# A change to a kernel

A Trainium2 kernel in raw Bass. Each change is traced through the code before it is run; then its result is given, and at the end why.

## The kernel

This version passes the check below. Parts that the changes do not touch are left out, as marked.

~~~python
from contextlib import ExitStack
import concourse.bass as bass
from concourse import mybir
from concourse.alu_op_type import AluOpType as ALU
F32 = mybir.dt.float32
F32R = mybir.dt.float32r
I32 = mybir.dt.int32
ACT = mybir.ActivationFunctionType
AX = mybir.AxisListType
P = 128
HEADS = 16
EPS = 1e-5
def graph_block_program(nc, x, xT, adj, adjT, wqT, wkT, wvT, woT, router_w, router_b, expert_w,
                        gamma, beta, out):
    B, N, D = x.shape
    E = router_w.shape[2]
    C = D // P
# ... lines 18 to 24 stand in the diff
    conv_dram = nc.dram_tensor("conv_scratch", (P, B, D), F32, kind="Internal").ap()
    with ExitStack() as ctx:
        def sem(name):
            return ctx.enter_context(nc.semaphore(name))
        expert_of = ctx.enter_context(nc.sbuf_tensor("expert_of", [1, B], I32))
        moments = ctx.enter_context(nc.sbuf_tensor("moments", [P, E * 2 * D], F32))
        ident = ctx.enter_context(nc.sbuf_tensor("ident", [P, P], F32))
        constants = ctx.enter_context(nc.sbuf_tensor("constants", [P, 2], F32))
        ones, minus_half = constants[:, 0:1], constants[:, 1:2]
        bank = [ctx.enter_context(nc.psum_tensor(f"bank{i}", [P, 512], F32)) for i in range(8)]
        ps_heads = bank[0:4]
        ps_a, ps_b, ps_c, ps_small = bank[4:8]
        p1 = ExitStack()
        def sb(name, shape, dt=F32):
            return p1.enter_context(nc.sbuf_tensor(name, shape, dt))
# ... lines 40 to 51 stand in the diff
        oT_hi = sb("oT_hi", [P, C, P], F32R)
        oT_lo = sb("oT_lo", [P, C, P], F32R)
        x1 = sb("x1", [P, 2, D])
        yT_hi = sb("yT_hi", [P, 2, C, P], F32R)
# ... lines 56 to 62 stand in the diff
        row_sum = sb("row_sum", [P, 2, HEADS])
        inv_sum = sb("inv_sum", [P, HEADS])
        norm = sb("norm", [P, 10])
        stats, mean_var, var_eps, rstd = norm[:, 0:6], norm[:, 6:8], norm[:, 8:9], norm[:, 9:10]
        sums = sb("sums", [P, C])
        router = sb("router", [1, 4 * E + 3])
        rb, logits, ranked, rank = (router[:, i * E:(i + 1) * E] for i in range(4))
        top, best, neg_best = (router[:, i:i + 1] for i in range(4 * E, 4 * E + 3))
        ld_w = [sem(f"ld_w{i}") for i in range(4)]
        ld_const = sem("ld_const")
        ld_expert = sem("ld_expert")
        moments_cleared = sem("moments_cleared")
        st_expert = sem("st_expert")
# ... lines 76 to 86 stand in the diff
        x_split = sem("x_split")
        x_rounded = sem("x_rounded")
        moments_added = sem("moments_added")
        rstd_made = sem("rstd_made")
        scores_done = sem("scores_done")
        qk_done = sem("qk_done")
        v_done = sem("v_done")
        turned = sem("turned")
        pv_done = sem("pv_done")
        proj_done = sem("proj_done")
        y_done = sem("y_done")
        router_done = sem("router_done")
        conv_done = sem("conv_done")
        qk_copied = sem("qk_copied")
        v_copied = sem("v_copied")
        probT_copied = sem("probT_copied")
        exp_done = sem("exp_done")
        oT_rounded = sem("oT_rounded")
        y_rounded = sem("y_rounded")
        conv_copied = sem("conv_copied")
        squared = sem("squared")
        w_rounded = sem("w_rounded")
        w_split = sem("w_split")
        biased = sem("biased")
        max_found = sem("max_found")
        max_doubled = sem("max_doubled")
        abs_found = sem("abs_found")
        sum_inverted = sem("sum_inverted")
        zero_rows_out = sem("zero_rows_out")
        normalised = sem("normalised")
        oT_split = sem("oT_split")
        residual_added = sem("residual_added")
        stats_taken = sem("stats_taken")
        stats_passed = sem("stats_passed")
        stats_joined = sem("stats_joined")
        var_ready = sem("var_ready")
        x1_ready = sem("x1_ready")
        sums_copied = sem("sums_copied")
        y_split = sem("y_split")
        expert_rounded = sem("expert_rounded")
        expert_split = sem("expert_split")
        logits_made = sem("logits_made")
        top_found = sem("top_found")
        ranked_made = sem("ranked_made")
# ... lines 131 to 152 stand in the diff
        READY = 4 + E
        phase_one = ExitStack()
        block = phase_one.enter_context(nc.Block())
        @block.sync
        def _(sp):
            def load_xT(pair):
                wait(sp, x_split, pair)
                sp.dma_start(xT_in[:, :, :], xT[:, bass.ds(pair, 1), :].rearrange(
                    "p g (c n) -> p (g c) n", c=C)).then_inc(ld_xT, 16)
# ... lines 162 to 174 stand in the diff
                    wait(sp, x1_ready, b + 1)
                    par = pv_mod(u, -3, 2)
                    sp.dma_start(x1_dram[:, bass.ds(b, 1), :].rearrange("p b d -> p (b d)"),
                                 x1[:, par, :]).then_inc(st_x1[par], 16)
# ... lines 179 to 201 stand in the diff
                    e = sp.value_load(expert_of[0:1, bass.ds(b, 1)], min_val=0, max_val=E - 1)
                    if isinstance(b, int) and b == 0:
                        sp.wait_ge(st_expert, 32 * E)
                    wait(sp, conv_done, b)
                    sp.dma_start(expert_hi[:, :, :].bitcast(F32), expert_hi_dram[bass.ds(e, 1), :, :, :].rearrange(
# ... lines 207 to 220 stand in the diff
                        sp.wait_ge(expert_split, e)
                        sp.dma_start(expert_hi_dram[e - 1, :, :, :],
                                     expert_hi[:, :, :].bitcast(F32)).then_inc(st_expert, 16)
                        sp.dma_start(expert_lo_dram[e - 1, :, :, :],
                                     expert_lo[:, :, :].bitcast(F32)).then_inc(st_expert, 16)
                    if e < E:
                        sp.dma_start(moments[:, 0:C * D], expert_w[:, e * C * D:(e + 1) * C * D]
                                     ).then_inc(ld_expert, 16)
# ... lines 229 to 239 stand in the diff
                pool.memset(rank[:, e:e + 1], float(E - e)).then_inc(pool_ready, 1)
            pool.wait_ge(pool_zeroed, 1)
# ... lines 242 to 257 stand in the diff
                    if isinstance(b, int) and b == 0:
                        pool.wait_ge(moments_cleared, 1)
                    wait(pool, squared, b + 1)
# ... lines 261 to 272 stand in the diff
                                       ALU.pow).then_inc(rstd_made, 1)
            run_slots(pool, slot, -4)
        @block.tensor
        def _(pe):
            def mm(dst, lhsT, rhs, start, stop):
                return pe.matmul(dst, lhsT, rhs, start=start, stop=stop)
            def mm3(dst, lhs, rhs):
                n = len(lhs)
                for i, ((lh, ll), (rh, rl)) in enumerate(zip(lhs, rhs)):
                    mm(dst, lh, rh, i == 0, False)
                    mm(dst, lh, rl, False, False)
                    last = mm(dst, ll, rh, False, i == n - 1)
# ... lines 285 to 318 stand in the diff
                        return
                    if c == 0:
                        wait(pe, normalised, b + 1)
                        if live(t):
                            wait(pe, biased, HPC * (t + 1))
                        wait(pe, probT_copied, C * b)
                    for h in range(HPC):
                        last = pe.transpose(ps_heads[c][:, h * P:(h + 1) * P],
                                            prob[:, pv_mod(u, -1, 2), HPC * c + h, :], ident[:, :])
                    last.then_inc(turned, 1)
                def times_v(c):
                    b = t - 1
                    if not live(b):
                        return
                    if c == 0:
                        wait(pe, v_copied, b + 1)
                        wait(pe, y_split, b - 1)
                    wait(pe, probT_copied, C * b + c + 1)
                    for h in range(HPC):
                        col = (HPC * c + h) * HD
                        last = mm(ps_c[HD * h:HD * h + HD, c * P:(c + 1) * P],
                                  v[:, pv_mod(u, -1, 4), col:col + HD], probT[:, HPC * c + h, :], True, True)
# ... lines 341 to 364 stand in the diff
                turn(1)
                turn(2)
                turn(3)
                b = t - 3
# ... lines 369 to 375 stand in the diff
                        wait(pe, y_split, b)
                    wait(pe, expert_known, b)
# ... lines 378 to 392 stand in the diff
                        [(w_hi["o"][:, j, :], w_lo["o"][:, j, :]) for j in range(C)]).then_inc(proj_done, 1)
                b, y2 = t - 4, u % 2
                if live(b):
                    if live(t + 2):
                        wait(pe, v_copied, t + 3)
                    else:
                        wait(pe, squared, b)
                    wait(pe, ld_hi, (b + 1) * 16)
                    for c in range(C):
                        mm(ps_a[:, :], yT_hi[:, y2, c, :], expert_hi[:, c, :], c == 0, False)
                        mm(ps_a[:, :], yT_lo[:, y2, c, :], expert_hi[:, c, :], False, False)
                    wait(pe, ld_lo, (b + 1) * 16)
                    for c in range(C):
                        last = mm(ps_a[:, :], yT_hi[:, y2, c, :], expert_lo[:, c, :], False, c == C - 1)
                    last.then_inc(conv_done, 1)
                b = t - 3
                if live(b):
                    if isinstance(b, int) and b == 0:
                        pe.wait_ge(ld_const, 32)
                    wait(pe, y_split, b + 1)
                    for c in range(C):
                        last = mm(ps_small[0:1, P + 2:P + 2 + E], sums[:, c:c + 1],
                                  rw[:, c, :], c == 0, c == C - 1)
# ... lines 416 to 433 stand in the diff
                        wait(act, turned, C * (t - 1) + c + 1)
                        wait(act, pv_done, t - 1)
                        act.activation(probT[:, HPC * c:HPC * (c + 1), :].rearrange("p h n -> p (h n)"),
                                       ps_heads[c][:, :], ACT.Copy).then_inc(probT_copied, 1)
                def exps(b, par2, h0, h1):
                    if live(b):
                        for h in range(h0, h1):
                            last = act.activation(prob[:, par2, h, :], prob[:, par2, h, :], ACT.Exp,
                                                  bias=neg_max2[:, par2, h:h + 1], scale=2.0,
                                                  accum_out=row_sum[:, par2, h:h + 1])
                        if h1 == HEADS:
                            last.then_inc(exp_done, 1)
                b = t - 2
                if live(b):
                    wait(act, pv_done, b + 1)
                    wait(act, proj_done, b)
# ... lines 450 to 457 stand in the diff
                    act.activation(v[:, pv_mod(u, 2, 4), :], ps_a[:, :], ACT.Copy).then_inc(v_copied, 1)
                for c in range(C):
                    copy_turned(c)
                b = t - 3
                if live(b):
                    y2 = pv_mod(u, -3, 2)
                    wait(act, y_done, b + 1)
                    wait(act, conv_done, b - 1)
                    act.activation(yT_hi[:, y2, 0:C - 1, :], ps_c[:, 0:(C - 1) * Y].rearrange(
                        "p (c n) -> p c n", c=C - 1)[:, :, 0:P], ACT.Copy)
                    act.activation(yT_hi[:, y2, C - 1, :], ps_small[:, 0:P], ACT.Copy).then_inc(y_rounded, 1)
                if live(t):
                    wait(act, abs_found, t + 1)
                    wait(act, max_doubled, t + 1)
# ... lines 472 to 485 stand in the diff
                dve.wait_ge(ld_w[i], 16)
                stage = prob[:, i % 2, :, :].rearrange("p h m -> p (h m)")
                hi = w_hi[k][:, :, :].rearrange("p c d -> p (c d)")
                dve.tensor_copy(hi, stage).then_inc(w_rounded, 1)
                dve.wait_ge(w_rounded, i + 1)
                dve.tensor_tensor(w_lo[k][:, :, :].rearrange("p c d -> p (c d)"), stage,
                                  hi.bitcast(F32), ALU.subtract).then_inc(w_split, 1)
            dve.wait_ge(w_split, 4)
            dve.wait_ge(pool_ready, READY)
            dve.wait_ge(ld_const, 32)
            def split_expert(e):
                dve.wait_ge(ld_expert, 16 * (e + 1))
                if e:
                    dve.wait_ge(st_expert, 32 * e)
                hi = expert_hi[:, :, :].rearrange("p c d -> p (c d)")
                dve.tensor_copy(hi, moments[:, 0:C * D]).then_inc(expert_rounded, 1)
                dve.wait_ge(expert_rounded, e + 1)
                dve.tensor_tensor(expert_lo[:, :, :].rearrange("p c d -> p (c d)"), moments[:, 0:C * D],
                                  hi.bitcast(F32), ALU.subtract).then_inc(expert_split, 1)
# ... lines 505 to 513 stand in the diff
                    wait(dve, proj_done, b)
                    dve.tensor_tensor(oT_lo[:, :, :].rearrange("p c n -> p (c n)"), ps_c[:, :],
                                      oT_hi[:, :, :].rearrange("p c n -> p (c n)").bitcast(F32),
# ... lines 517 to 530 stand in the diff
                    p2 = pv_mod(u, -1, 2)
                    wait(dve, exp_done, b + 1)
                    dve.reciprocal(inv_sum[:, :], row_sum[:, p2, :]).then_inc(sum_inverted, 1)
                    wait(dve, sum_inverted, b + 1)
                    dve.scalar_tensor_tensor(out=inv_sum[:, :], in0=abs_max[:, p2, :], scalar=0.0,
                                             in1=inv_sum[:, :], op0=ALU.not_equal,
                                             op1=ALU.mult).then_inc(zero_rows_out, 1)
                    wait(dve, zero_rows_out, b + 1)
                    dve.tensor_tensor(prob[:, p2, :, :], prob[:, p2, :, :],
                                      inv_sum[:, :].unsqueeze(2).to_broadcast([P, HEADS, P]),
                                      ALU.mult).then_inc(normalised, 1)
                if live(t):
                    wait(dve, biased, HPC * (t + 1))
                    dve.tensor_reduce(neg_max2[:, u % 2, :], prob[:, u % 2, :, :], AX.X, ALU.max,
                                      negate=True).then_inc(max_found, 1)
                    wait(dve, max_found, t + 1)
                    dve.tensor_scalar(neg_max2[:, u % 2, :], neg_max2[:, u % 2, :], 2.0, None,
                                      ALU.mult).then_inc(max_doubled, 1)
                    dve.tensor_reduce(abs_max[:, u % 2, :], prob[:, u % 2, :, :], AX.X, ALU.max,
                                      apply_absolute_value=True).then_inc(abs_found, 1)
                if isinstance(t, int) and -1 <= t <= E - 2:
                    split_expert(t + 1)
                b = t - 3
                if live(b):
                    y2 = pv_mod(u, -3, 2)
                    wait(dve, y_rounded, b + 1)
                    wide = ps_c[:, 0:(C - 1) * Y].rearrange("p (c n) -> p c n", c=C - 1)
                    dve.tensor_copy(sums[:, 0:C - 1], wide[:, :, P])
                    dve.tensor_copy(sums[:, C - 1:C], ps_small[:, P:Y]).then_inc(sums_copied, 1)
                    dve.tensor_tensor(yT_lo[:, y2, 0:C - 1, :], wide[:, :, 0:P],
                                      yT_hi[:, y2, 0:C - 1, :].bitcast(F32), ALU.subtract)
                    dve.tensor_tensor(yT_lo[:, y2, C - 1, :], ps_small[:, 0:P],
                                      yT_hi[:, y2, C - 1, :].bitcast(F32), ALU.subtract).then_inc(y_split, 1)
                b = t - 2
# ... lines 565 to 575 stand in the diff
                    wait(dve, stats_taken, b + 1)
                    dve.sem_inc(stats_passed)
                    dve.bn_aggr(mean_var[:, :], stats[:, :]).then_inc(stats_joined, 1)
                    wait(dve, stats_joined, b + 1)
                    dve.tensor_scalar(var_eps[:, :], mean_var[:, 1:2], EPS, None,
                                      ALU.add).then_inc(var_ready, 1)
                    wait(dve, rstd_made, b + 1)
                    dve.tensor_scalar(x1[:, p2, :], x1[:, p2, :], mean_var[:, 0:1], rstd[:, :],
                                      ALU.subtract, ALU.mult).then_inc(x1_ready, 1)
                b = t - 3
                if live(b):
                    wait(dve, router_done, b + 1)
                    dve.tensor_tensor(logits[:, :], ps_small[0:1, P + 2:P + 2 + E], rb[:, :],
                                      ALU.add).then_inc(logits_made, 1)
                    wait(dve, logits_made, b + 1)
                    dve.tensor_reduce(top[:, :], logits[:, :], AX.X, ALU.max).then_inc(top_found, 1)
                    wait(dve, top_found, b + 1)
                    dve.scalar_tensor_tensor(out=ranked[:, :], in0=logits[:, :], scalar=top[:, :],
# ... lines 594 to 601 left out
                    dve.tensor_scalar(expert_of[:, bass.ds(b, 1)], neg_best[:, :], float(E), None,
                                      ALU.add).then_inc(expert_known, 1)
            run_slots(dve, slot, -2)
# ... lines 605 to 607 left out
def phase_two(nc, ctx, v):
    (B, D, E, C, N) = (v[k] for k in ("B", "D", "E", "C", "N"))
# ... lines 610 to 613 left out
    moments, bank = v["moments"], v["bank"]
    G = 4
    NG = B // G
    RING = 8 if NG % 8 == 0 and NG > 8 else 4
# ... lines 618 to 620 left out
    assert NG % RING == 0 and NG > RING and G == 4
    def sb(name, shape, dt=F32):
        return ctx.enter_context(nc.sbuf_tensor(name, shape, dt))
    def sem(name):
        return ctx.enter_context(nc.semaphore(name))
# ... lines 626 to 633 left out
    number = sb("number", [1, B])
    is_expert = sb("is_expert", [1, E, B])
# ... lines 636 to 638 left out
    conv_in = sb("conv_in", [P, RING, G, D])
    x1_in = sb("x1_in", [P, RING, G, D])
# ... lines 641 to 668 left out
    def run_graphs(eng, graph, lag):
        for s in range(RING * G):
            graph(0, s, lambda n: 0 <= n < B)
        with eng.Fori(1, NG // RING, 1) as k:
            for s in range(RING * G):
                graph(k, s, lambda n: True)
        for s in range(lag):
            graph(NG // RING, s, lambda n: 0 <= n < B)
    def run_groups(eng, group, lag):
        for r in range(RING):
            group(0, r, lambda g: 0 <= g < NG)
        with eng.Fori(1, NG // RING, 1) as k:
# ... lines 681 to 684 left out
    def place(s, lag):
        at = (s - lag) % (RING * G)
        return at // G, at % G
    def wait_scaled(eng, g, j):
        if j < ACT_GRAPHS:
            eng.wait_ge(act_scaled, g * ACT_GRAPHS + j + 1)
        else:
            eng.wait_ge(dve_scaled, g * (G - ACT_GRAPHS) + j - ACT_GRAPHS + 1)
    block = ctx.enter_context(nc.Block())
    @block.sync
    def _(sp):
        sp.dma_start(gamma_t[:, :], v["gamma"].rearrange("p e c -> p (e c)")).then_inc(ld_bn, 16)
        sp.dma_start(beta_t[:, :], v["beta"].rearrange("p e c -> p (e c)")).then_inc(ld_bn, 16)
        def group(k, r, live):
            g = k * RING + r
            if live(g):
                if not isinstance(k, int) or k > 0:
                    sp.wait_ge(st_g[r], k * 16)
                sp.dma_start(conv_in[:, r, :, :], conv_dram[:, bass.ds(g * G, G), :]).then_inc(ld_g[r], 16)
                sp.dma_start(x1_in[:, r, :, :], x1_dram[:, bass.ds(g * G, G), :]).then_inc(ld_g[r], 16)
            if live(g - STORE_LAG):
                b, r2 = g - STORE_LAG, (r - STORE_LAG) % RING
                sp.wait_ge(finished, (b + 1) * G)
                sp.dma_start(out[bass.ds(b * G, G), :, :].rearrange("b n d -> n b d"),
                             x1_in[:, r2, :, :]).then_inc(st_g[r2], 16)
        run_groups(sp, group, STORE_LAG)
        for r in range(RING):
            sp.wait_ge(st_g[r], 16 * (NG // RING))
    @block.tensor
    def _(pe):
        for kind in range(2):
            for e in range(E):
                for j in range(C):
                    at = (e * 2 + kind) * D + j * P
                    pe.matmul(bank[kind][:, e * C + j:e * C + j + 1], moments[:, at:at + P], ones[:, :],
                              start=True, stop=True)
        pe.wait_ge(counted, 1)
        pe.matmul(bank[2][:, 0:E], ones[0:1, :].to_broadcast([1, P]), graphs[:, :], start=True,
                  stop=True).then_inc(summed, 1)
        pe.wait_ge(columns_ready, 1)
        def graph(k, s, live):
            n, (r, j) = k * (RING * G) + s, place(s, 0)
            if live(n):
# ... lines 728 to 731 left out
                for c in range(C):
                    last = pe.transpose(ps_turned[j][:, c * P:(c + 1) * P],
                                        conv_in[:, r, j, c * P:(c + 1) * P], ident[:, :])
                last.then_inc(turned, 1)
            m, (_, j) = n - 1, place(s, 1)
            if live(m):
# ... lines 738 to 740 left out
                for c in range(C):
                    last = pe.transpose(ps_back[j][:, c * P:(c + 1) * P], bnT[:, j, c, :], ident[:, :])
                last.then_inc(turned_back, 1)
        run_graphs(pe, graph, 1)
    @block.gpsimd
    def _(pool):
        pool.wait_ge(var_known, 1)
        pool.tensor_tensor(inv_std_t[:, :, :], var_t[:, :, :], minus_half[:, :].unsqueeze(2).to_broadcast(
            [P, E, C]), ALU.pow).then_inc(inverted, 1)
        def group(k, r, live):
# ... lines 751 to 754 left out
            pool.tensor_tensor(rstd[:, r % 4, :], var_eps[:, r % 2, :], minus_half[:, :].to_broadcast([P, G]),
# ... lines 756 to 758 left out
    def _(act):
        act.wait_ge(columns_ready, 1)
        def graph(k, s, live):
            n, (r, j) = k * (RING * G) + s, place(s, 0)
            if live(n) and j < ACT_GRAPHS:
# ... lines 764 to 766 left out
                e = act.value_load(expert_of[0:1, bass.ds(n, 1)], min_val=0, max_val=E - 1)
                for c in range(C):
                    column = bass.ds(e * C + c, 1)
                    last = act.activation(bnT[:, j, c, :], ps_turned[j][:, c * P:(c + 1) * P], ACT.Identity,
                                          bias=shift_t[:, column], scale=scale_t[:, column])
                last.then_inc(act_scaled, 1)
# ... lines 773 to 780 left out
    def _(dve):
# ... lines 782 to 788 left out
        per_node = inv_nodes[:, :].unsqueeze(2).to_broadcast([P, E, C])
# ... lines 790 to 794 left out
        step(dve.tensor_scalar(nodes[:, :], bank[2][:, 0:E], float(N), 1.0, ALU.mult, ALU.max))
# ... lines 796 to 802 left out
        step(dve.tensor_tensor(var_t[:, :, :], var_t[:, :, :], mean_sq_t[:, :, :], ALU.subtract))
# ... lines 804 to 807 left out
        dve.tensor_tensor(wide(shift_t), wide(beta_t), mean_t[:, :, :],
                          ALU.subtract).then_inc(columns_ready, 1)
# ... lines 810 to 816 left out
        def graph(k, s, live):
            n, (r, j) = k * (RING * G) + s, place(s, 0)
            if live(n) and j >= ACT_GRAPHS:
# ... lines 820 to 822 left out
                e = dve.value_load(expert_of[0:1, bass.ds(n, 1)], min_val=0, max_val=E - 1)
                for c in range(C):
                    column = bass.ds(e * C + c, 1)
                    last = dve.tensor_scalar(bnT[:, j, c, :], ps_turned[j][:, c * P:(c + 1) * P],
                                             scale_t[:, column], shift_t[:, column], ALU.mult, ALU.add)
                last.then_inc(dve_scaled, 1)
            m, (r, j) = n - JOIN_LAG, place(s, JOIN_LAG)
            g = k * RING + (s - JOIN_LAG) // G
            if live(m):
# ... lines 832 to 836 left out
                if j == G - 1:
                    dve.wait_ge(stats_taken, m + 1)
                    dve.sem_inc(dve_passed)
                    for i in range(G):
                        last = dve.bn_aggr(mean_var[:, r % 2, i, :], stats[:, i, :])
                    last.then_inc(stats_joined, 1)
# ... lines 843 to 849 left out
def kernel(x, adj, L0_gnn_Wq, L0_gnn_Wk, L0_gnn_Wv, L0_gnn_Wo, L1_gnn_router_w, L1_gnn_router_b,
# ... lines 851 to 854 left out
    x, adj = np.asarray(x), np.asarray(adj)
    B, N, D = x.shape
    E = L1_gnn_bn_gamma.shape[0]
    C = D // P
    def weight(w):
        w = np.asarray(w).T.reshape(C, P, D)
        return w.transpose(1, 0, 2).reshape(P, C * D)
    arrays = {
        "x": x,
        "xT": x.reshape(B // 2, 2 * N, C, P).transpose(3, 0, 2, 1).reshape(P, B // 2, C * 2 * N),
        "adj": adj,
        "adjT": adj.transpose(2, 0, 1),
# ... lines 867 to 870 left out
        "expert_w": np.asarray(L1_gnn_expert_w).reshape(E, C, P, D).transpose(2, 0, 1, 3).reshape(P, E * C * D),
# ... lines 872 to 877 left out
    out = nc.dram_tensor("out", (B, N, D), F32, kind="ExternalOutput").ap()
# ... lines 879 to 881 left out
~~~

## The check

Each version is built for the chip and then run in the instruction-level simulator with its race detector on. The run must end, and the outputs must be finite and agree with the reference within bounds. A version can fail by a data race, a semaphore race, a deadlock, NaN or inf, wrong values, a read of memory that it has not written, or a refusal by the build. The simulator fills memory that was never written with NaN and refuses most reads of bytes that still belong to an earlier tile.

## Change 1, to the kernel above

~~~diff
--- before.py
+++ after.py
@@ -18,7 +18,7 @@
     HPC = HEADS // C
     HD = D // HEADS
     HALF_SCALE = 0.5 * float(D) ** -0.5
-    assert N == P and HD == 32 and B % 4 == 0 and B >= 20
+    assert N == P and HD == 32 and C == 4 and B % 8 == 0 and B >= 32
     x1_dram = nc.dram_tensor("x1_scratch", (P, B, D), F32, kind="Internal").ap()
     expert_hi_dram = nc.dram_tensor("expert_hi_scratch", (E, P, C, D), F32, kind="Internal").ap()
     expert_lo_dram = nc.dram_tensor("expert_lo_scratch", (E, P, C, D), F32, kind="Internal").ap()
@@ -40,12 +40,12 @@
         w_hi = {k: sb(f"w{k}_hi", [P, C, D], F32R) for k in "qkvo"}
         w_lo = {k: sb(f"w{k}_lo", [P, C, D], F32R) for k in "qkvo"}
         xT_in = sb("xT_in", [P, C, 2 * P])
-        xT_hi = sb("xT_hi", [P, 2, C, 2 * P], F32R)
-        xT_lo = sb("xT_lo", [P, 2, C, 2 * P], F32R)
-        x_in = sb("x_in", [P, 2, D])
-        adj_in = sb("adj_in", [P, 2, 2, P])
-        adjT_in = sb("adjT_in", [P, 2, 2, P + 1])
-        qk = sb("qk", [P, 2, C, 2, 2 * P])
+        xT_hi = sb("xT_hi", [P, 2, C, 4 * P], F32R)
+        xT_lo = sb("xT_lo", [P, 2, C, 4 * P], F32R)
+        x_in = sb("x_in", [P, D])
+        adj_in = sb("adj_in", [P, 2, P])
+        adjT_in = sb("adjT_in", [P, 2, P + 1])
+        qk = sb("qk", [P, 4, C, 2, P])
         v = sb("v", [P, 4, D])
         prob = sb("prob", [P, 2, HEADS, P])
         probT = sb("probT", [P, HEADS, P])
@@ -56,7 +56,7 @@
         yT_lo = sb("yT_lo", [P, 2, C, P], F32R)
         expert_hi = sb("expert_hi", [P, C, D], F32R)
         expert_lo = sb("expert_lo", [P, C, D], F32R)
-        conv = sb("conv", [P, 2, 2, D])
+        conv = sb("conv", [P, 2, D])
         rw = sb("rw", [P, C, E])
         neg_max2 = sb("neg_max2", [P, 2, HEADS])
         abs_max = sb("abs_max", [P, 2, HEADS])
@@ -76,11 +76,11 @@
         ld_hi = sem("ld_hi")
         ld_lo = sem("ld_lo")
         ld_xT = sem("ld_xT")
-        ld_x = [sem("ld_x0"), sem("ld_x1")]
+        ld_x = sem("ld_x")
         ld_adj = [sem("ld_adj0"), sem("ld_adj1")]
         ld_adjT = [sem("ld_adjT0"), sem("ld_adjT1")]
         st_x1 = [sem("st_x1_0"), sem("st_x1_1")]
-        st_conv = [sem("st_conv0"), sem("st_conv1")]
+        st_conv = sem("st_conv")
         pool_zeroed = sem("pool_zeroed")
         pool_ready = sem("pool_ready")
         pool_passed = sem("pool_passed")
@@ -131,22 +131,25 @@
         best_found = sem("best_found")
         best_negated = sem("best_negated")
         expert_known = sem("expert_known")
-        SLOT_LOOP_START, SLOT_LOOP_END, SLOT_END = 8, B - 8, B + 5
+        SLOT_LOOP_START, SLOT_LOOP_END, SLOT_END = 8, B - 16, B + 5
         def run_slots(eng, slot, first):
             for t in range(first, SLOT_LOOP_START):
-                slot(t // 4, t % 4, lambda b: 0 <= b < B)
-            with eng.Fori(SLOT_LOOP_START // 4, SLOT_LOOP_END // 4, 1) as i:
-                for u in range(4):
-                    slot(i, u, lambda b: True)
+                slot(t // 4, t % 4, t // 4 % 2, lambda b: 0 <= b < B)
+            with eng.Fori(SLOT_LOOP_START // 8, SLOT_LOOP_END // 8, 1) as i:
+                for side in range(2):
+                    for u in range(4):
+                        slot(i * 2 + side, u, side, lambda b: True)
             for t in range(SLOT_LOOP_END, SLOT_END):
-                slot(t // 4, t % 4, lambda b: 0 <= b < B)
+                slot(t // 4, t % 4, t // 4 % 2, lambda b: 0 <= b < B)
         def wait(eng, s, value):
             if not isinstance(value, int) or value > 0:
                 eng.wait_ge(s, value)
         def half(i, u, k=0):
             return i * 2 + (u + k) // 2
-        def quarter(i, u, k=0):
-            return i + (u + k) // 4
+        def units(side, c, k):
+            return qk[:, :, c, k, :] if side == 0 else qk[:, c, :, k, :]
+        def graph_units(side, g, rows, c, k):
+            return qk[rows, g, c, k, :] if side == 0 else qk[rows, c, g, k, :]
         def pv_mod(u, k, m):
             return (u + k) % m
         Y = P + 1
@@ -162,13 +165,14 @@
             for i, (k, w) in enumerate(zip("vqko", (wvT, wqT, wkT, woT))):
                 if i == 1:
                     load_xT(0)
+                    sp.dma_start(conv[:, :, :].rearrange("p k d -> p (k d)"), xT[:, 1, :]).then_inc(ld_xT, 16)
                 if i >= 2:
                     sp.wait_ge(w_split, i - 1)
                 sp.dma_start(prob[:, i % 2, :, :].rearrange("p h m -> p (h m)"),
                              w).then_inc(ld_w[i], 16)
             for dst, src in ((rw[:, :, :], router_w), (rb[:, :], router_b.unsqueeze(0))):
                 sp.dma_start(dst, src).then_inc(ld_const, 16)
-            def slot(i, u, live):
+            def slot(i, u, side, live):
                 t = i * 4 + u
                 b = t - 3
                 if live(b):
@@ -179,23 +183,20 @@
                 b = t - 5
                 if live(b):
                     wait(sp, conv_copied, b + 1)
-                    par = pv_mod(u, -5, 2)
                     sp.dma_start(conv_dram[:, bass.ds(b, 1), :].rearrange("p b d -> p (b d)"),
-                                 conv[:, par, 0, :]).then_inc(st_conv[par], 16)
-                if u % 2 == 0:
-                    g = half(i, u)
-                    pair = g + 1
-                    if live(2 * pair):
-                        par = (u // 2 + 1) % 2
-                        wait(sp, biased, 8 * g)
-                        sp.dma_start(adj_in[:, par, :, :], adj[bass.ds(2 * pair, 2), :, :].rearrange(
-                            "b n m -> n b m")).then_inc(ld_adj[par], 16)
-                    pair = g - 1
-                    if live(2 * pair):
-                        par = (u // 2 + 1) % 2
-                        wait(sp, y_done, 2 * g - 4)
-                        sp.dma_start(adjT_in[:, par, :, 0:P], adjT[:, bass.ds(2 * pair, 2), :]
-                                     ).then_inc(ld_adjT[par], 16)
+                                 conv[:, 0, :]).then_inc(st_conv, 16)
+                b = t + 1
+                if live(b):
+                    par = (u + 1) % 2
+                    wait(sp, biased, HPC * (b - 1))
+                    sp.dma_start(adj_in[:, par, :], adj[bass.ds(b, 1), :, :].rearrange(
+                        "b n m -> n (b m)")).then_inc(ld_adj[par], 16)
+                b = t - 2
+                if live(b):
+                    par = u % 2
+                    wait(sp, y_done, b - 1)
+                    sp.dma_start(adjT_in[:, par, 0:P], adjT[:, bass.ds(b, 1), :].rearrange(
+                        "m b n -> m (b n)")).then_inc(ld_adjT[par], 16)
                 b = t - 4
                 if live(b):
                     wait(sp, expert_known, b + 1)
@@ -207,14 +208,15 @@
                         "e p c d -> p (e c) d")).then_inc(ld_hi, 16)
                     sp.dma_start(expert_lo[:, :, :].bitcast(F32), expert_lo_dram[bass.ds(e, 1), :, :, :].rearrange(
                         "e p c d -> p (e c) d")).then_inc(ld_lo, 16)
-                if live(t):
-                    wait(sp, residual_added, t - 1)
-                    sp.dma_start(x_in[:, u % 2, :], x[bass.ds(t, 1), :, :].rearrange(
-                        "b n d -> n (b d)")).then_inc(ld_x[u % 2], 16)
-                if u % 2 == 0:
-                    g = half(i, u)
-                    if live(2 * (g + 3)) and (not isinstance(t, int) or g + 3 > 0):
-                        load_xT(g + 3)
+                b = t - 1
+                if live(b):
+                    wait(sp, residual_added, b)
+                    sp.dma_start(x_in[:, :], x[bass.ds(b, 1), :, :].rearrange(
+                        "b n d -> n (b d)")).then_inc(ld_x, 16)
+                if u >= 2:
+                    pair = i * 2 + u + 3
+                    if live(2 * pair):
+                        load_xT(pair)
                 if isinstance(t, int) and -2 <= t <= E - 2:
                     e = t + 2
                     if e >= 1:
@@ -229,11 +231,11 @@
             run_slots(sp, slot, -4)
             for par in range(2):
                 sp.wait_ge(st_x1[par], 16 * (B // 2))
-                sp.wait_ge(st_conv[par], 16 * (B // 2))
+            sp.wait_ge(st_conv, 16 * B)
         @block.gpsimd
         def _(pool):
             pool.memset(ident[:, :], 0.0).then_inc(pool_zeroed, 1)
-            pool.memset(adjT_in[:, :, :, P:P + 1], 1.0 / N).then_inc(pool_ready, 1)
+            pool.memset(adjT_in[:, :, P:P + 1], 1.0 / N).then_inc(pool_ready, 1)
             pool.memset(ones[:, :], 1.0).then_inc(pool_ready, 1)
             pool.memset(minus_half[:, :], -0.5).then_inc(pool_ready, 1)
             for e in range(E):
@@ -242,16 +244,21 @@
             pool.affine_select(out=ident[:, :], in_=ident[:, :], compare_op=ALU.not_equal, fill=1.0,
                                base=0, pattern=[[-1, P]], channel_multiplier=1).then_inc(pool_ready, 1)
             pool.wait_ge(pool_ready, READY - 1)
-            def split_xT(pair, par):
+            def split_xT(pair, par, at, staged):
                 wait(pool, ld_xT, 16 * (pair + 1))
-                wait(pool, v_done, 2 * pair - 2)
-                wait(pool, qk_done, C * (pair - 1))
+                if at == 0:
+                    wait(pool, v_done, 2 * pair - 4)
+                    wait(pool, qk_done, 4 * pair - 8)
                 pool.sem_inc(pool_passed)
-                pool.tensor_copy(xT_hi[:, par, :, :], xT_in[:, :, :]).then_inc(x_rounded, 1)
+                part = slice(2 * P * at, 2 * P * at + 2 * P)
+                pool.tensor_copy(xT_hi[:, par, :, part], staged).then_inc(x_rounded, 1)
                 wait(pool, x_rounded, pair + 1)
-                pool.tensor_tensor(xT_lo[:, par, :, :], xT_in[:, :, :],
-                                   xT_hi[:, par, :, :].bitcast(F32), ALU.subtract).then_inc(x_split, 1)
-            def slot(i, u, live):
+                pool.tensor_tensor(xT_lo[:, par, :, part], staged,
+                                   xT_hi[:, par, :, part].bitcast(F32), ALU.subtract).then_inc(x_split, 1)
+            pool.wait_ge(ld_xT, 32)
+            split_xT(0, 0, 0, xT_in[:, :, :])
+            split_xT(1, 0, 1, conv[:, :, :].rearrange("p k (c n) -> p (k c) n", c=C // 2))
+            def slot(i, u, side, live):
                 t = i * 4 + u
                 b = t - 5
                 if live(b):
@@ -261,12 +268,12 @@
                     e = pool.value_load(expert_of[0:1, bass.ds(b, 1)], min_val=0, max_val=E - 1)
                     wait(pool, moments_added, b)
                     acc = moments[:, bass.ds(e * 2 * D, 2 * D)]
-                    pool.tensor_tensor(acc, acc, conv[:, pv_mod(u, -5, 2), :, :].rearrange("p k d -> p (k d)"),
+                    pool.tensor_tensor(acc, acc, conv[:, :, :].rearrange("p k d -> p (k d)"),
                                        ALU.add).then_inc(moments_added, 1)
-                if u % 2 == 0:
-                    pair = half(i, u) + 2
-                    if live(2 * pair):
-                        split_xT(pair, (u // 2) % 2)
+                if u >= 2:
+                    pair = i * 2 + u + 2
+                    if live(2 * pair) and (not isinstance(t, int) or pair >= 2):
+                        split_xT(pair, side, u - 2, xT_in[:, :, :])
                 if live(t - 2):
                     wait(pool, var_ready, t - 1)
                     pool.tensor_tensor(rstd[:, :], var_eps[:, :], minus_half[:, 0:1],
@@ -285,34 +292,29 @@
                 return last
             pe.wait_ge(pool_ready, READY)
             pe.wait_ge(w_split, 3)
-            def slot(i, u, live):
+            def slot(i, u, side, live):
                 t = i * 4 + u
-                pair = half(i, u)
-                par = u // 2
+                quad_live = live(4 * (i + 1)) if isinstance(t, int) else True
                 def scores():
                     if not live(t):
                         return
-                    wait(pe, qk_copied, C * (pair + 1))
+                    wait(pe, qk_copied, 2 * C * (i + 1))
                     wait(pe, biased, HPC * t)
                     wait(pe, probT_copied, C * (t - 1))
-                    side = u % 2 * P
                     for c in range(C):
                         for h in range(HPC):
                             rows = slice(HD * h, HD * h + HD)
-                            last = mm(ps_heads[h][:, c * P:(c + 1) * P], qk[rows, par, c, 0, side:side + P],
-                                      qk[rows, par, c, 1, side:side + P], True, True)
+                            last = mm(ps_heads[h][:, c * P:(c + 1) * P], graph_units(side, u, rows, c, 0),
+                                      graph_units(side, u, rows, c, 1), True, True)
                     last.then_inc(scores_done, 1)
-                def project_qk(c, dst):
-                    nxt, npar = pair + 1, (par + 1) % 2
-                    if not live(2 * nxt):
+                def project(k, c, dst):
+                    if not quad_live:
                         return
-                    wait(pe, x_split, nxt + 1)
-                    for i, k in enumerate("qk"):
-                        last = mm3(dst[:, i * 2 * P:(i + 1) * 2 * P],
-                                   [(w_hi[k][:, j, c * P:(c + 1) * P], w_lo[k][:, j, c * P:(c + 1) * P])
-                                    for j in range(C)],
-                                   [(xT_hi[:, npar, j, :], xT_lo[:, npar, j, :]) for j in range(C)])
-                    last.then_inc(qk_done, 1)
+                    wait(pe, x_split, 2 * (i + 2))
+                    nxt = (side + 1) % 2
+                    mm3(dst[:, :],
+                        [(w_hi[k][:, j, c * P:(c + 1) * P], w_lo[k][:, j, c * P:(c + 1) * P]) for j in range(C)],
+                        [(xT_hi[:, nxt, j, :], xT_lo[:, nxt, j, :]) for j in range(C)]).then_inc(qk_done, 1)
                 def turn(c):
                     b = t - 1
                     if not live(b):
@@ -341,24 +343,28 @@
                     if c == C - 1:
                         last.then_inc(pv_done, 1)
                 scores()
-                if live(2 * (pair + 1)):
+                copied = 2 * C * (i + 1) + 2 * u
+                if quad_live:
                     if live(t - 5):
                         wait(pe, squared, t - 4)
                     else:
                         wait(pe, v_copied, t + 2)
-                project_qk((2 * u) % C, ps_a)
-                if live(2 * (pair + 1)):
+                project("q", u, ps_a)
+                if quad_live:
                     if live(t - 3):
                         wait(pe, residual_added, t - 2)
                     else:
-                        wait(pe, qk_copied, C * (pair + 1) + (2 * u) % C)
-                project_qk((2 * u) % C + 1, ps_b)
+                        wait(pe, qk_copied, copied)
+                project("k", u, ps_b)
                 b = t + 2
                 if live(b):
-                    nxt, npar = pair + 1, (par + 1) % 2
-                    wait(pe, qk_copied, C * nxt + (2 * u) % C + 1)
+                    xpar, at = (side + (u + 2) // 4) % 2, (u + 2) % 4 * P
+                    if quad_live:
+                        wait(pe, qk_copied, copied + 1)
+                    else:
+                        wait(pe, squared, t - 4)
                     mm3(ps_a[:, :],
-                        [(xT_hi[:, npar, j, u % 2 * P:u % 2 * P + P], xT_lo[:, npar, j, u % 2 * P:u % 2 * P + P])
+                        [(xT_hi[:, xpar, j, at:at + P], xT_lo[:, xpar, j, at:at + P])
                          for j in range(C)],
                         [(w_hi["v"][:, j, :], w_lo["v"][:, j, :]) for j in range(C)]).then_inc(v_done, 1)
                 turn(0)
@@ -369,7 +375,7 @@
                 if live(b):
                     p4 = pv_mod(u, -3, 4)
                     wait(pe, x1_ready, b + 1)
-                    wait(pe, ld_adjT[p4 // 2], 16 * (quarter(i, u, -3) + 1))
+                    wait(pe, ld_adjT[p4 % 2], 16 * (half(i, u, -3) + 1))
                     if live(t - 2):
                         wait(pe, oT_split, t - 1)
                     else:
@@ -378,15 +384,15 @@
                     for c in range(C):
                         lhsT = x1[:, p4 % 2, c * P:(c + 1) * P]
                         dst = ps_c[:, c * Y:(c + 1) * Y] if c < C - 1 else ps_small[:, 0:Y]
-                        last = mm(dst, lhsT, adjT_in[:, p4 // 2, p4 % 2, :], True, True)
+                        last = mm(dst, lhsT, adjT_in[:, p4 % 2, :], True, True)
                     last.then_inc(y_done, 1)
                 b = t - 2
                 if live(b):
                     wait(pe, oT_split, b + 1)
                     if isinstance(b, int) and b == 0:
                         pe.wait_ge(w_split, 4)
-                    if live(2 * (pair + 1)):
-                        wait(pe, qk_copied, C * (pair + 1) + (2 * u) % C + 2)
+                    if quad_live:
+                        wait(pe, qk_copied, copied + 2)
                     else:
                         wait(pe, residual_added, b)
                     mm3(ps_b[:, :], [(oT_hi[:, j, :], oT_lo[:, j, :]) for j in range(C)],
@@ -416,18 +422,17 @@
                     last.then_inc(router_done, 1)
                 for c in range(C):
                     times_v(c)
-            run_slots(pe, slot, -2)
+            run_slots(pe, slot, -4)
         @block.scalar
         def _(act):
-            def slot(i, u, live):
+            def slot(i, u, side, live):
                 t = i * 4 + u
-                pair, par = half(i, u), u // 2
-                nxt, npar = pair + 1, (par + 1) % 2
-                def copy_qk(c, src):
-                    if live(2 * nxt):
-                        wait(act, qk_done, C * nxt + c + 1)
-                        wait(act, scores_done, 2 * (nxt - 1))
-                        act.activation(qk[:, npar, c, :, :].rearrange("p k n -> p (k n)"), src[:, :],
+                quad_live = live(4 * (i + 1)) if isinstance(t, int) else True
+                def copy_projected(k, c, src):
+                    if quad_live:
+                        wait(act, qk_done, 2 * C * (i + 1) + 2 * c + k + 1)
+                        wait(act, scores_done, t + 1)
+                        act.activation(units((side + 1) % 2, c, k), src[:, :].rearrange("p (g n) -> p g n", g=4),
                                        ACT.Copy).then_inc(qk_copied, 1)
                 def copy_turned(c):
                     if live(t - 1):
@@ -450,8 +455,8 @@
                     act.activation(oT_hi[:, :, :].rearrange("p c n -> p (c n)"), ps_c[:, :],
                                    ACT.Copy).then_inc(oT_rounded, 1)
                 exps(t - 1, pv_mod(u, -1, 2), HEADS // 2, HEADS)
-                copy_qk((2 * u) % C, ps_a)
-                copy_qk((2 * u) % C + 1, ps_b)
+                copy_projected(0, u, ps_a)
+                copy_projected(1, u, ps_b)
                 if live(t + 2):
                     wait(act, v_done, t + 3)
                     wait(act, pv_done, t - 1)
@@ -472,14 +477,14 @@
                 exps(t, u % 2, 0, HEADS // 2)
                 b = t - 4
                 if live(b):
-                    p2 = u % 2
                     wait(act, conv_done, b + 1)
-                    if not isinstance(t, int) or b // 2 > 0:
-                        wait(act, st_conv[p2], 16 * half(i, u, -4))
-                    wait(act, moments_added, b - 1)
-                    act.activation(conv[:, p2, 0, :], ps_a[:, :], ACT.Copy).then_inc(conv_copied, 1)
-                    act.activation(conv[:, p2, 1, :], ps_a[:, :], ACT.Square).then_inc(squared, 1)
-            run_slots(act, slot, -2)
+                    if isinstance(t, int) and b == 0:
+                        act.wait_ge(x_split, 2)
+                    wait(act, st_conv, 16 * b)
+                    wait(act, moments_added, b)
+                    act.activation(conv[:, 0, :], ps_a[:, :], ACT.Copy).then_inc(conv_copied, 1)
+                    act.activation(conv[:, 1, :], ps_a[:, :], ACT.Square).then_inc(squared, 1)
+            run_slots(act, slot, -4)
         @block.vector
         def _(dve):
             for i, k in enumerate("vqko"):
@@ -505,9 +510,8 @@
                 if e == E - 1:
                     dve.wait_ge(expert_split, E)
                     dve.memset(moments[:, :], 0.0).then_inc(moments_cleared, 1)
-            def slot(i, u, live):
+            def slot(i, u, side, live):
                 t = i * 4 + u
-                pair, par = half(i, u), u // 2
                 b = t - 2
                 if live(b):
                     wait(dve, oT_rounded, b + 1)
@@ -517,14 +521,14 @@
                                       ALU.subtract).then_inc(oT_split, 1)
                 if live(t):
                     wait(dve, scores_done, t + 1)
-                    wait(dve, ld_adj[par], 16 * (quarter(i, u) + 1))
+                    wait(dve, ld_adj[u % 2], 16 * (half(i, u) + 1))
                     wait(dve, turned, C * (t - 1))
                     for h in range(HPC):
                         dve.scalar_tensor_tensor(
                             out=prob[:, u % 2, h:HEADS:HPC, :],
                             in0=ps_heads[h][:, :].rearrange("p (c m) -> p c m", c=C),
                             scalar=HALF_SCALE,
-                            in1=adj_in[:, par, u % 2, :].unsqueeze(1).to_broadcast([P, C, P]),
+                            in1=adj_in[:, u % 2, :].unsqueeze(1).to_broadcast([P, C, P]),
                             op0=ALU.mult, op1=ALU.add).then_inc(biased, 1)
                 b = t - 1
                 if live(b):
@@ -565,11 +569,11 @@
                 if live(b):
                     p2 = u % 2
                     wait(dve, proj_done, b + 1)
-                    wait(dve, ld_x[p2], 16 * (half(i, u, -2) + 1))
+                    wait(dve, ld_x, 16 * (b + 1))
                     wait(dve, y_done, b - 1)
                     if not isinstance(t, int) or b // 2 > 0:
                         wait(dve, st_x1[p2], 16 * half(i, u, -2))
-                    dve.tensor_tensor(x1[:, p2, :], ps_b[:, :], x_in[:, p2, :],
+                    dve.tensor_tensor(x1[:, p2, :], ps_b[:, :], x_in[:, :],
                                       ALU.add).then_inc(residual_added, 1)
                     wait(dve, residual_added, b + 1)
                     dve.bn_stats(stats[:, :], x1[:, p2, :]).then_inc(stats_taken, 1)
~~~

### Trace

1. Hunks in order.
- Asserts: C == 4, B % 8 == 0, B >= 32.
- Buffers: `xT_hi`/`xT_lo` widen to four graphs; `x_in`, `adj_in`, `adjT_in` and `conv` halve; `qk` becomes `[P, 4, C, 2, P]`.
- Semaphores: `ld_x` and `st_conv` become single.
- `run_slots` gains `side`; the loop steps 8 slots; `units` and `graph_units` are added.
- sync: pair 1 of xT goes into `conv`; adj, adjT and x are loaded per graph; `load_xT` moves to u >= 2.
- gpsimd: two splits before the slots, then splits at u >= 2.
- tensor: `project(k, c, dst)` writes 512 columns into `ps_a` or `ps_b`; new waits; start at -4.
- scalar: `copy_projected`, single `conv`, start at -4.
- vector: new indices for adj and x.

2. Space. Per partition, xT grows by 16384 bytes. Savings are 2048 (x_in), 1024 (adj_in), 1032 (adjT_in) and 4096 (conv), so net +8184. The buffers independent of E and B come to about 193544 bytes. moments adds 4096E, rw and router about 32E + 12, and expert_of 4B. For E = 4 this is 210068 + 4B against the about 208 KiB usable that the Trainium skill gives in "SBUF — State Buffer". It fits at least up to B = 600. E and B are not printed, so no refusal can be shown.

3. Loop cover. `Fori(1, (B-16)//8)` runs t = 8..B-17 and the tail begins at B-16, a multiple of 8, so side is 0 there. For B = 32 the loop runs once, t = 8..15, and the tail begins at 16. At t = -4, i = -1 and side = 1. The cover closes.

4. qk layout. Side 0 stores graph g, unit c at `qk[:, g, c, k, :]`, side 1 at `qk[:, c, g, k, :]`. At slot u the next quad's unit u lands, for next side 1, in `qk[:, u, :, k, :]`, exactly graph u of the current side. The copy waits `scores_done, t + 1`, so those reads are over. The other direction is the mirror. `scores` waits `qk_copied, 2*C*(i+1)`, 8 per quad: 8 for quad 0, 16 for quad 1. This closes.

5. xT reuse. The split of pair 4 overwrites quad 0 in par 0 and waits `v_done` 4 and `qk_done` 8. Quad 0 has v for b = 0..3 and 8 projections, so both counts are complete. Pair 6 waits 8 and 16. At t = 2 the v projection of b = 4 takes xpar 1, at 0, and that quad was covered by `x_split` 4. Closes.

6. Operands of the first two splits. `conv` is `[P, 2, 512]`, viewed as `[P, 4, 256]`, and xT[:, 1, :] has 1024 columns. Pool waits `ld_xT` 32, the total of both loads, before it splits, so the shared semaphore is not read part-filled. ACT waits `x_split` 2 before its first write of `conv`. Closes.

7. Are all pairs loaded? SP at u >= 2 takes `pair = i * 2 + u + 3`. At t = -2 (i = -1, u = 2) pair is 3; at t = -1 it is 4; at t = 2 and 3 they are 5 and 6. The prologue loads 0 and 1. Pair 2 would need t = -5, and `run_slots(sp, slot, -4)` starts later. Nothing loads pair 2.

8. Consequence. Pool at t = -2 computes `pair = i * 2 + u + 2` = 2 and waits `ld_xT` >= 48. The semaphore holds 32. The next increment is `load_xT(3)`, behind `wait(sp, x_split, pair)` = 3, while `x_split` is 2. Only Pool's split of pair 2 can raise it. SP and Pool wait on each other for ever, on every schedule. The question left is whether something goes wrong earlier.

9. PE at t = -4. `quad_live` is live(0), true. live(t-5) is false, so the wait is `v_copied, -2`, skipped by `value > 0`. `project("q", 0, ps_a)` waits `x_split` 2 and raises `qk_done` to 1. live(t-3) is false, so `qk_copied, copied` = 0 is skipped, and `project("k", 0, ps_b)` follows. b = t + 2 = -2 is not live, so there is no v projection and no `qk_copied, copied + 1` wait. The remaining parts are not live.

10. ACT at t = -4. `copy_projected(0, 0, ps_a)` waits `qk_done` >= 1, reads all of `ps_a` and increments `qk_copied` to 1. Its other wait, scores_done -3, is empty.

11. PE at t = -3. Does anything order its write of `ps_a` behind that read? `scores` returns at once. live(-8) is false and `v_copied, t + 2` = -1 is skipped. `project("q", 1, ps_a)` waits only `x_split` 2, already met, and its first matmul has start True. The first nonempty `qk_copied` wait is for 2, before `project("k", 1, ps_b)`, after the `ps_a` write. No path leads from `qk_copied` 1 to this matmul.

12. Could other waits cover it? `pool_ready` and `w_split` 3 precede the slots and do not depend on ACT. `x_split` comes from Pool, which has not waited on ACT by then. So the read and the write of one bank on two engines are unordered. The page "PSUM — Partial Sum Buffer" of the Trainium skill says the hardware does not arbitrate such accesses. The intervening k projection makes a real overlap unlikely in time, but time is not an order.

13. The same at t = -2: q of unit 2 has `v_copied` 0, skipped, while the copy of q unit 1 raises `qk_copied` to 3 and PE has waited only for 2. At t = -1 the wait `v_copied` 1 covers the earlier reads, since ACT issues the v copy after the projection copies. In steady state `squared, t - 4` follows all earlier ACT reads of `ps_a`. The hole lies in the two slots added by starting at -4.

14. Is step 11 reached before the hang? PE needs `x_split` 2, made by the Pool prologue, and `w_split` 3. SP loads the weights before its slots, with waits w_split 1 and 2 that DVE meets. SP slots -4 and -3 do not touch `load_xT`. So PE issues the second q projection without needing pair 2. PE itself first needs pair 2 at t = 0, through `x_split` 4.

15. Other places. `st_conv` 16*b and `ld_x` 16*(b+1) each have one DMA in flight at a time: the x load waits `residual_added` b, and conv is rewritten only after the previous store. adj waits `biased` HPC*(b-1), leaving two buffers consistent. adjT waits `y_done` b-1 for the same parity. These close.

16. Weighing. Two faults stand. The unordered `ps_a` write against ACT's read at t = -3 is met first, as the detector sees the accesses in order. The SP and Pool deadlock over pair 2 is certain, but shows only when all progress stops. The forecast is a data race on `ps_a`, with the hang close behind should the detector judge by actual overlap or report only at the end.

Verdict before the run: it fails with a data race (chance of passing: 2 in 100).

### Result

The version failed with a data race.

~~~text
PsumBankConflict: PSUM bank conflict (core 0): Activation READ(bank4) and the earlier PE WRITE(bank4) both use PSUM bank 4, partitions 0-31, and nothing orders them: the earlier instruction is PE instruction #30 and engine Activation is only synchronized with PE instructions through #12.
Prior Instruction I-2200 :  PE Matmult out=[dt.float32@bank4_set:[[512, 128], [1, 512]]] in=[dt.float32r@xT_hi_set+512:[[4096, 128], [1, 512]], dt.float32r@wq_lo_set+640:[[2048, 128], [1, 128]]] start_tensor_calc=False stop_tensor_calc=False tile_size=(128, 128) tile_position=(0, 0) 
Current Instruction I-6964 : ACT Activation wait:S[qk_done]>=1 out=[dt.float32@qk_set:[[4096, 128], [1024, 4], [1, 128]]] in=[dt.float32@bank4_set:[[512, 128], [1, 512]], 0, 1, 0] func=ActivationFunctionType.Copy  update:S[qk_copied]++1
~~~

## Trying a fix

Step 11 found it. Bank4 is `ps_a`; PE #30 is the sixth matmul of q unit 1 (`wq_lo_set+640`), while ACT's copy waits only `qk_done` 1, covering #12. PE needs `qk_copied` at `copied - 1` there. Step 7's missing load of pair 2 is mended too.

~~~diff
--- before.py
+++ after.py
@@ -173,4 +173,5 @@
             for dst, src in ((rw[:, :, :], router_w), (rb[:, :], router_b.unsqueeze(0))):
                 sp.dma_start(dst, src).then_inc(ld_const, 16)
+            load_xT(2)
             def slot(i, u, side, live):
                 t = i * 4 + u
@@ -350,4 +351,5 @@
                     else:
                         wait(pe, v_copied, t + 2)
+                        wait(pe, qk_copied, copied - 1)
                 project("q", u, ps_a)
                 if quad_live:
~~~

At t = -3 and -2 PE now waits for `qk_copied` 1 and 3, the previous q copies; later values 5, 7, 9 are already implied. `load_xT(2)` waits `x_split` 2, which Pool reaches without SP's slots, and brings `ld_xT` to 48 for Pool's third split. `load_xT(3)` then meets `x_split` 3. The new waits form no cycle. The remaining risk is a hidden fault in the rebuilt slots or in left-out lines, which seems small. Chance of passing: 87 in 100.

The patched version passed the check.

The run confirms the two edits together: the check ends with no bank conflict and no hang, though nothing was run on a chip. The added wait cures the race. It binds at t = -3 and -2 and is already implied from -1 to 4, so the change keeps its layout and early start. The `load_xT(2)` line, which mends the second fault, was not tested alone.

## Why change 1 failed

Two engines that touch one bank and quadrant of PSUM must be ordered, by the PSUM page of the Trainium skill. Before the change the slots began at t = -2, where the v projection of graph 0 waited `qk_copied` 1 before it rewrote `ps_a`; at t = -1 `v_copied` 1 held.

The second fault, which the run never reached, has its own rule: each count waited for needs increments that do not depend on anything the waiter does after that wait.

A chip can be harmed by the first: overlapping accesses are not arbitrated and can corrupt the read, and a late copy would take q1 for q0. No chip run shows it.

The trace in hindsight. Steps 10 and 11 decided the race and hold.

One step is false in part. Step 13: "The hole lies in the two slots added by starting at -4". The added slots are -4 and -3, while the unordered q writes are at -3 and -2, as the step's own first sentence has it.

The first result settles the doubt of step 16: the checker reported the race before the hang. It does not settle step 12's "unlikely in time"; the message calls the PE write the earlier one.

The deadlock of steps 7 and 8 recounts correctly but was never seen in a run. The patched version lacks it, since it calls `load_xT(2)` before SP's slots.

To carry over. When a pipeline is started some slots earlier, evaluate each wait that frees a buffer, such as a PSUM bank, in the first slots, and find what orders the next write behind the last read wherever the value is zero or negative and the wait is dropped.
